# A change to a kernel

A Trainium2 kernel in raw Bass. Each change is traced through the code before it is run; then its result is given, and at the end why.

## The inputs

From the reference program:

~~~python
kernel_name = 'mk_adaln_d1_jaxref_r8_7af9f9'
~~~

The reference program's inputs, by name, type and shape:

~~~text
L0_attn_x: float32 [8, 512, 128]
L0_attn_ln_g: float32 [128]
L0_attn_ln_b: float32 [128]
L0_attn_W_qkv: float32 [128, 384]
L0_attn_b_qkv: float32 [384]
L0_attn_W_gate: float32 [128, 128]
L0_attn_b_gate: float32 [128]
L0_attn_W_proj: float32 [128, 128]
L0_attn_b_proj: float32 [128]
L0_ffn_w12: float32 [8, 512, 128]
L0_ffn_w3: float32 [8, 128, 256]
L0_ffn_gate_w: float32 [8, 128]
L0_c: float32 [8, 128]
L0_wmod: float32 [128, 768]
~~~

## The kernel

This version passes the check below. Parts that the changes do not touch are left out, as marked.

~~~python
import concourse.bass as bass
from concourse import mybir
from contextlib import ExitStack
import math
def adaln_block(nc, x, ln_g, ln_b, w_qkv, b_qkv, w_gate, b_gate, w_proj, b_proj, w12, w3, gate_w, c, wmod, out):
    fp32 = mybir.dt.float32
    f32r = mybir.dt.float32r
    ALU = mybir.AluOpType
    ACT = mybir.ActivationFunctionType
    AX = mybir.AxisListType
    B, T, D = x.shape
    NT = T // 128
    HEADS, DH = 16, D // 16
    E, H2, _ = w12.shape
    H = H2 // 2
    KH = H // 128
    EPS = 1e-5
# ... lines 18 to 20 left out
    SA, CA, GA, SB, CB, GB = range(6)
    M = E * KH
# ... lines 23 to 29 stand in the diff
    ctx = ExitStack()
    with ctx:
        def sb(name, shape, dt=fp32):
            return ctx.enter_context(nc.sbuf_tensor(name, shape, dt))
# ... lines 34 to 37 left out
        x_all = sb("x_all", [128, B * NT, D])
        ident = sb("ident", [128, 128])
        centre = sb("centre", [128, 128])
        mean_w = sb("mean_w", [128, 128])
        headsum = sb("headsum", [128, 128])
# ... lines 43 to 48 left out
        rows = sb("rows", [NROWS, D])
        cols = sb("cols", [128, NROWS])
        silu_c = sb("silu_c", [128, B])
# ... lines 52 to 57 stand in the diff
        mod = sb("mod", [128, 6, B])
        minus_bg = sb("minus_bg", [128, 1])
# ... lines 60 to 77 left out
        hT = two("hT", [128, T])
# ... lines 79 to 84 left out
        xh = sb("xh", [128, T])
        gate = sb("gate", [128, T])
        tk = sb("tk", [128, T])
        uk = sb("uk", [128, T])
        kT = two("kT", [128, T])
        tq = sb("tq", [128, T])
        uq = sb("uq", [128, T])
        qT = two("qT", [128, T])
        v_hi = two("v_hi", [128, T], f32r)
        v_lo = two("v_lo", [128, T], f32r)
        ksum = sb("ksum", [128, T])
        qk = sb("qk", [128, T])
# ... lines 97 to 121 left out
        w12_nat = two("w12_nat", [128, H2 // 128, D])
        w3_nat = two("w3_nat", [128, H])
        w12_hi = sb("w12_hi", [128, E * H2], f32r)
        w12_lo = sb("w12_lo", [128, E * H2], f32r)
        w3_hi = sb("w3_hi", [128, E * H], f32r)
        w3_lo = sb("w3_lo", [128, E * H], f32r)
        h2_hi = two("h2_hi", [128, T], f32r)
        h2_lo = two("h2_lo", [128, T], f32r)
        act_h = [tk, uk] + kT
# ... lines 131 to 141 stand in the diff
            cstats_done cmeanvar_done cvareps_done crstd_done cxn_done cxnT_done h2T_done h2hi_done h2lo_done
            score_p score_done route ratio_done prob_done probT_p probT_done prob_out prob_passed
            p_in0 p_in1 p_in2 p_in3 w12_in0 w12_in1 w3_in0 w3_in1 w12T_p w3T_p w12hi_done w12lo_done w3hi_done w3lo_done
# ... lines 145 to 147 left out
        PRIMED = {"x2T_p", "x2_done", "outT_done", "outT_p",
# ... lines 149 to 152 left out
        def wait(eng, name, count):
            if isinstance(count, int) and count <= 0:
                return
            eng.wait_ge(s[name], count + 1 if name in PRIMED else count)
# ... lines 157 to 165 left out
        def lagged(b, p, i, lag, has_back, has_old, M=M):
# ... lines 167 to 224 left out
        def _(pool):
            pool.memset(sel[:, :, :], 0.0).then_inc(s["ident0"], 1)
            pool.memset(ident[:, :], 0.0).then_inc(s["ident0"], 1)
            pool.memset(headsum[:, :], 1.0).then_inc(s["ident0"], 1)
            pool.wait_ge(s["ident0"], 3)
            pool.affine_select(out=sel[:, :, :].rearrange("p j (h i) -> p j h i", i=DH),
# ... lines 231 to 233 left out
                .then_inc(s["selects"], 1)
            pool.affine_select(out=ident[:, :], in_=ident[:, :], compare_op=ALU.not_equal, fill=1.0, base=0,
                               pattern=[[-1, 128]], channel_multiplier=1).then_inc(s["ident_ready"], 1)
            pool.memset(minus_half[:, :], -0.5).then_inc(s["consts"], 1)
            pool.memset(eps_tiles[:, :], EPS).then_inc(s["consts"], 1)
            pool.memset(euler[:, :], math.e).then_inc(s["consts"], 1)
            pool.memset(mean_w[:, :], 1.0 / D).then_inc(s["consts"], 1)
            hs = headsum[:, :].rearrange("p (h i) -> p h i", i=DH)
            pool.affine_select(out=hs, in_=hs, compare_op=ALU.is_ge, fill=0.0, base=0,
                               pattern=[[-DH, HEADS], [0, DH]], channel_multiplier=1).then_inc(s["selects"], 1)
            pool.wait_ge(s["selects"], 2)
            pool.affine_select(out=hs, in_=hs, compare_op=ALU.is_ge, fill=0.0, base=DH - 1,
                               pattern=[[DH, HEADS], [0, DH]], channel_multiplier=-1).then_inc(s["selects"], 1)
            pool.iota(iota_i[:, :], pattern=[[1, E]], base=0, channel_multiplier=0).then_inc(s["selects"], 1)
            def rstd_of(prefix, f, p):
                wait(pool, f"{prefix}meanvar_done", f + 1)
                wait(pool, f"{prefix}xn_done", f - 1)
                pool.tensor_tensor(vareps[p][:, :], meanvar[p][:, :, 1], eps_tiles[:, 0:NT], ALU.add)\
                    .then_inc(s[f"{prefix}vareps_done"], 1)
                wait(pool, f"{prefix}vareps_done", f + 1)
                pool.tensor_tensor(rstd[p][:, :], vareps[p][:, :], minus_half[:, 0:NT], ALU.pow)\
# ... lines 255 to 261 stand in the diff
                pool.tensor_tensor(first_rstd[:, tokens], first_vareps[:, tokens], minus_half[:, tokens], ALU.pow)\
                    .then_inc(s["rstd1_done"], 1)
            first_rstd_of(slice(0, 2 * NT), 1)
            def front_d(f, fp, i):
                if i == 1:
                    rstd_of("c", f, fp)
                if i == 11:
                    wait(pool, "route", f * LINKS + (DIFF + 1))
                    pool.tensor_tensor(ratio[:, :], euler[:, :], diff[:, :], ALU.pow).then_inc(s["ratio_done"], 1)
# ... lines 271 to 288 stand in the diff
                        wait(pool, "y_p", pb * DH + (pj + 1 - NW))
# ... lines 290 to 301 stand in the diff
            pipelined(pool, step_b)
            def step_d(b, p, has_back, has_front, has_old):
                f, fp = b + 1, 1 - p
                for i in range(M):
                    for pb, pp, pi in lagged(b, p, i, LAG, has_back, has_old):
                        wait(pool, "silu_done", pb * M + (pi + 1))
                        wait(pool, "pup_done", pb * M + (pi + 1))
                        pool.tensor_tensor(act_h[pi % RING][:, :], act_h[pi % RING][:, :], pup[pi % 2][:, :], ALU.mult)\
                            .then_inc(s["hid_done"], 1)
                    if has_front:
                        front_d(f, fp, i)
            pipelined(pool, step_d, lead=False)
        @block.scalar
        def _(act):
# ... lines 316 to 323 left out
            act.wait_ge(s["cols_ready"], 1)
            act.activation(silu_c[:, :], cols[:, C_:C_ + B], ACT.Silu).then_inc(s["siluc"], 1)
            act.wait_ge(s["projp"], 1)
            act.activation(proj_j[:, 0:DH // 2, :], bank[5][:, :].rearrange("p (b d) -> p b d", d=D), ACT.Copy)
            act.activation(proj_j[:, DH // 2:DH, :], bank[6][:, :].rearrange("p (b d) -> p b d", d=D), ACT.Copy)\
# ... lines 329 to 335 stand in the diff
            def front_d(f, fp, i, to):
                if i == 5:
                    wait(act, "cxnT_done", f + 1)
                    wait(act, "h2lo_done", f - 1)
                    wait(act, "score_p", f - 1)
                    act.activation(hT[fp][:, :], to[:, :], ACT.Identity, bias=column(mod[:, SB, :], f),
                                   scale=column(mod[:, CB, :], f)).then_inc(s["h2T_done"], 1)
                if i == 8:
                    wait(act, "h2T_done", f + 1)
                    wait(act, "up_p", (f - 1) * M)
                    act.activation(h2_hi[fp][:, :], hT[fp][:, :], ACT.Copy).then_inc(s["h2hi_done"], 1)
                if i == 15:
                    wait(act, "probT_p", f + 1)
                    wait(act, "prob_out", 16 * f)
                    act.activation(probT[:, :], to[0:E, :], ACT.Copy).then_inc(s["probT_done"], 1)
            def step_b(b, p, has_back, has_front, has_old):
                f, fp = b + 1, 1 - p
                if has_front:
                    act.wait_ge(s["shift_done"], 1 if isinstance(f, int) and f < 2 else 2)
                    wait(act, "xnT_done", f - 1)
                    for t in range(NT):
# ... lines 357 to 367 stand in the diff
                    act.activation(hc[:, :], bank[1][:, :], ACT.Copy).then_inc(s["hc_done"], 1)
                    wait(act, "var_p", f)
                    act.activation(sq[:, :], bank[1][:, :], ACT.Square).then_inc(s["sq_done"], 1)
                    if isinstance(f, int) and f == 0:
# ... lines 372 to 378 stand in the diff
                    wait(act, "expz_done", f + 1)
                    act.activation(expz[:, :], expz[:, :], ACT.Ln, bias=1.0).then_inc(s["softplus_done"], 1)
                if has_back:
                    wait(act, "den_p", b + 1)
                    act.activation(ln_den[:, :], bank[3][:, :], ACT.Ln, bias=eps_col[:, :]).then_inc(s["lnden_done"], 1)
                    wait(act, "lnden_done", b + 1)
                    wait(act, "qn_done", b)
                    act.activation(inv_den[:, :], ln_den[:, :], ACT.Exp, scale=-1.0).then_inc(s["invden_done"], 1)
                if has_front:
                    wait(act, "var_p", f + 1)
                    act.activation(ln_var[:, :], bank[1][:, :], ACT.Ln, bias=eps_col[:, :]).then_inc(s["lnvar_done"], 1)
                    wait(act, "softplus_done", f + 1)
                    wait(act, "gate_done", f)
# ... lines 392 to 407 stand in the diff
                    act.activation(yT[:, :], bank[7][:, :], ACT.Identity, bias=column(ga_bp, b - 1),
                                   scale=column(ga, b - 1)).then_inc(s["yT_done"], 1)
                if has_front:
                    act.wait_ge(s["setup_v"], 1)
                    wait(act, "v_p", f + 1)
                    wait(act, "vrep_p", f * DH - DH)
# ... lines 414 to 421 stand in the diff
            act.wait_ge(s["vrep_p"], B * DH)
            def step_d(b, p, has_back, has_front, has_old):
                f, fp = b + 1, 1 - p
                for i in range(M):
                    for pb, pp, pi in lagged(b, p, i, LAG, has_back, has_old):
                        wait(act, "up_p", pb * M + (pi + 1))
                        wait(act, "hidlo_done", pb * M + (pi + 1 - RING))
                        act.activation(act_h[pi % RING][:, :], bank[pi % 2 * 2][:, :], ACT.Silu)\
                            .then_inc(s["silu_done"], 1)
                    for pb, pp, pi in lagged(b, p, i, LAG + 2, has_back, has_old):
                        wait(act, "hid_done", pb * M + (pi + 1))
                        wait(act, "down_p", pb * M + (pi + 1 - RING))
                        act.activation(hid_hi[pi % RING][:, :], act_h[pi % RING][:, :], ACT.Copy)\
                            .then_inc(s["hidhi_done"], 1)
                    if i == LAG + 4 and has_old:
                        wait(act, "down_p", b * M)
                        wait(act, "outT_p", b - 1)
                        act.activation(yT[:, :], bank[4 + (1 - p)][:, :], ACT.Copy, scale=column(gb, b - 1))\
                            .then_inc(s["outT_done"], 1)
                    if has_front:
                        front_d(f, fp, i, bank[6])
            pipelined(act, step_d, lead=False)
# ... lines 444 to 454 stand in the diff
            def shift(tokens, n):
                dve.wait_ge(s["rstd1_done"], n)
# ... lines 457 to 495 stand in the diff
                for t in range(NT):
                    last = dve.bn_stats(stats[fp][:, t, :], x_all[:, bass.ds(f * NT + t, 1), :])
                last.then_inc(s[f"{prefix}stats_done"], 1)
# ... lines 499 to 501 left out
                for t in range(NT):
                    last = dve.bn_aggr(meanvar[fp][:, t, :], stats[fp][:, t, :])
                last.then_inc(s[f"{prefix}meanvar_done"], 1)
            def normalise(b, p, meanvar, rstd):
                for t in range(NT):
                    last = dve.tensor_scalar(xn[p][:, t, :], x_all[:, bass.ds(b * NT + t, 1), :],
                                             meanvar[:, t, 0:1], rstd[:, t:t + 1], ALU.subtract, ALU.mult)
                return last
# ... lines 510 to 516 stand in the diff
                    .then_inc(s["w3lo_done"], 1)
            full = [128, NT, E]
# ... lines 519 to 527 left out
            def first_max(scores, best, index, onehot):
                return [lambda: dve.tensor_reduce(best[:, :], scores[:, :, :], AX.X, ALU.max),
                        lambda: dve.tensor_tensor(rank[:, :, :], scores[:, :, :], wide(best), ALU.is_lt),
                        lambda: dve.scalar_tensor_tensor(rank[:, :, :], rank[:, :, :], float(E), each, ALU.mult,
                                                         ALU.add),
# ... lines 533 to 545 left out
            def front_d(f, fp, i, to):
                if i == 0:
                    batch_stats("c", f, fp)
                if i == 3:
                    wait(dve, "crstd_done", f + 1)
                    wait(dve, "cxnT_done", f - 1)
                    normalise(f, fp, meanvar[fp], rstd[fp]).then_inc(s["cxn_done"], 1)
                if i == 12:
                    wait(dve, "h2hi_done", f + 1)
                    wait(dve, "up_p", (f - 1) * M)
                    dve.tensor_tensor(h2_lo[fp][:, :], hT[fp][:, :], h2_hi[fp][:, :].bitcast(fp32),
                                      ALU.subtract).then_inc(s["h2lo_done"], 1)
                if i == 7:
                    wait(dve, "score_p", f + 1)
                    wait(dve, "route", f * LINKS)
                    dve.tensor_copy(score[:, :, :], to[:, 0:NT * E].rearrange("p (n e) -> p n e", e=E))\
                        .then_inc(s["score_done"], 1)
                    wait(dve, "score_done", f + 1)
                n = {7: (0, 2), 8: (2, 5), 9: (5, 8), 10: (8, 10), 11: (10, 12), 13: (12, 15), 14: (15, 18)}.get(i)
                if n:
                    route(f, n[0], routing[n[0]:n[1]])
# ... lines 567 to 575 stand in the diff
                            .then_inc(s["kv_done"], 1)
                        wait(dve, "kv_done", pb * DH + (pj + 1))
                        wait(dve, "qkvj_done", pb * DH + (pj + 1 - 2))
# ... lines 579 to 624 stand in the diff
            wait(dve, "q_done", B)
            wait(dve, "qkvj_done", B * DH)
            def step_d(b, p, has_back, has_front, has_old):
                f, fp = b + 1, 1 - p
                for i in range(M):
                    for pb, pp, pi in lagged(b, p, i, LAG, has_back, has_old):
                        e = pi // KH
                        wait(dve, "up_p", pb * M + (pi + 1))
                        wait(dve, f"p_in{e % RING}", pb * 32 + 16 * (e // RING + 1))
                        wait(dve, "hid_done", pb * M + (pi + 1 - 2))
                        dve.tensor_tensor(pup[pi % 2][:, :], bank[pi % 2 * 2 + 1][:, :], batch(prob_row, e % RING),
                                          ALU.mult).then_inc(s["pup_done"], 1)
                    for pb, pp, pi in lagged(b, p, i, LAG + 3, has_back, has_old):
                        wait(dve, "hidhi_done", pb * M + (pi + 1))
                        wait(dve, "down_p", pb * M + (pi + 1 - 2))
                        dve.tensor_tensor(hid_lo[pi % 2][:, :], act_h[pi % RING][:, :],
                                          hid_hi[pi % RING][:, :].bitcast(fp32), ALU.subtract)\
# ... lines 642 to 644 left out
                    if i == LAG + 7 and has_old:
                        wait(dve, "outT_p", b)
                        dve.wait_ge(s["stored"], 16 * b)
                        dve.tensor_tensor(out_sb[1 - p], bank[7][:, :].rearrange("p (n d) -> p n d", d=D),
                                          tiles(x_all, b - 1), ALU.add).then_inc(s["res_done"], 1)
            pipelined(dve, step_d, lead=False)
        @block.tensor
        def _(pe):
# ... lines 653 to 655 left out
            for j in range(DH):
                last = pe.matmul(bank[5 + j // 4][:, j % 4 * D:(j % 4 + 1) * D], sel[:, j, :], wproj_sb[:, :],
                                 start=True, stop=True)
            last.then_inc(s["projp"], 1)
            pe.wait_ge(s["small_in"], 16 * 7)
            pe.wait_ge(s["ident_ready"], 1)
            pe.transpose(bank[0][:, 0:NROWS], rows[:, :], ident[0:NROWS, 0:NROWS]).then_inc(s["cols_p"], 1)
            pe.wait_ge(s["siluc"], 1)
            pe.wait_ge(s["wmod_in"], 16)
            for ch in range(6):
                last = pe.matmul(bank[1][:, ch * B:(ch + 1) * B], wmod_sb[:, ch * D:(ch + 1) * D], silu_c[:, :],
                                 start=True, stop=True)
            last.then_inc(s["modp"], 1)
            def transposes(prefix, b, p, to):
                wait(pe, f"{prefix}xn_done", b + 1)
                for t in range(NT):
                    last = pe.transpose(to[:, t * 128:(t + 1) * 128], xn[p][:, t, :], ident[:, :])
                last.then_inc(s[f"{prefix}xnT_done"], 1)
            def v_columns(b, p, j):
                pe.wait_ge(s["projj"], 1)
                wait(pe, "vlo_done", b + 1)
                wait(pe, "kv_done", b * DH + (j + 1 - 2))
                pe.matmul(bank[5 + j % 2][:, :], sel_r[:, j, :], v_hi[p][:, :], start=True, stop=False)
                pe.matmul(bank[5 + j % 2][:, :], sel_r[:, j, :], v_lo[p][:, :], start=False, stop=True)\
# ... lines 680 to 684 left out
                pe.matmul(bank[7][:, :], proj_j[:, j, :], qkv_j[j % NW][:, :], start=(j == 0), stop=(j == DH - 1))\
                    .then_inc(s["y_p"], 1)
# ... lines 687 to 694 stand in the diff
                                        ident[:, :])
                last.then_inc(s["w3T_p"], 1)
            def front_d(f, fp, i, to):
                if i == 4:
                    wait(pe, "probT_done", f)
                    transposes("c", f, fp, to)
                if i == 6:
                    wait(pe, "h2T_done", f + 1)
                    for t in range(NT):
                        last = pe.matmul(to[:, t * E:(t + 1) * E], hT[fp][:, t * 128:(t + 1) * 128],
                                         cols[:, GW_:GW_ + E], start=True, stop=True)
                    last.then_inc(s["score_p"], 1)
                if i == 15:
                    wait(pe, "route", (f + 1) * LINKS)
                    for t in range(NT):
                        last = pe.transpose(to[0:E, t * 128:(t + 1) * 128], prob[:, t, :], ident[:, :])
                    last.then_inc(s["probT_p"], 1)
            def step_b(b, p, has_back, has_front, has_old):
                f, fp = b + 1, 1 - p
                for j in range(DH):
                    for pb, pp, pj in lagged_j(b, p, j, LAG_J - 1, has_back, has_old):
                        v_columns(pb, pp, pj)
# ... lines 717 to 736 stand in the diff
                            for ch in range(3):
# ... lines 738 to 768 stand in the diff
                        for t in range(NT):
                            last = pe.transpose(bank[1][:, t * 128:(t + 1) * 128], yT[:, t * 128:(t + 1) * 128],
                                                ident[:, :])
                        last.then_inc(s["x2T_p"], 1)
# ... lines 773 to 782 stand in the diff
            wait(pe, "tk_done", B)
            wait(pe, "tq_done", B)
            wait(pe, "kv_done", B * DH)
            wait(pe, "yT_done", B)
            wait(pe, "vlo_done", B)
            def step_d(b, p, has_back, has_front, has_old):
                f, fp = b + 1, 1 - p
                for i in range(M):
                    for pb, pp, pi in lagged(b, p, i, LAG, has_back, has_old):
                        e, k = pi // KH, pi % KH
                        if pi == 0:
                            wait(pe, "probT_done", pb + 1)
                            wait(pe, "w12lo_done", E)
                            wait(pe, "w3lo_done", E)
                            wait(pe, "h2lo_done", pb + 1)
                        wait(pe, "silu_done", pb * M + (pi + 1 - 2))
                        wait(pe, "pup_done", pb * M + (pi + 1 - 2))
                        for half in range(2):
# ... lines 801 to 804 left out
                            last = pe.matmul(o, w12_lo[:, w], h2_hi[pp][:, :], start=False, stop=True)
                        last.then_inc(s["up_p"], 1)
                    for pb, pp, pi in lagged(b, p, i, LAG + 4, has_back, has_old):
                        wait(pe, "hidlo_done", pb * M + (pi + 1))
# ... lines 809 to 816 left out
                    if i == LAG + 6 and has_old:
                        wait(pe, "outT_done", b)
                        wait(pe, "res_done", b - 1)
                        for t in range(NT):
                            last = pe.transpose(bank[7][:, t * 128:(t + 1) * 128], yT[:, t * 128:(t + 1) * 128],
# ... lines 822 to 849 left out
~~~

## The check

Each version is built for the chip and then run in the instruction-level simulator with its race detector on. The run must end, and the outputs must be finite and agree with the reference within bounds. A version can fail by a data race, a semaphore race, a deadlock, NaN or inf, wrong values, a read of memory that it has not written, or a refusal by the build. The simulator fills memory that was never written with NaN and refuses most reads of bytes that still belong to an earlier tile. The race detector takes semaphore waits and drains, with what follows from them, as order. Queue order serves between TensorE's matmuls and transposes, except in the row-tile case below; on another engine it does not order a compute instruction's write after an earlier compute instruction's read, whatever the distance. It also counts as data races, when nothing orders them, two engines on one PSUM bank and 32-partition quadrant, reads included; two matmuls from different row tiles of one tiling mode into one bank and quadrant; and two Pool instructions in which different Q7 cores both read or both write the same 16 partitions, the cores being counted from each operand's start partition. A wait on an engine's compute instruction covers its earlier compute instructions. Most reads of SBUF or PSUM bytes last written under another tensor's name are refused, padding included.

## Change 1, to the kernel above

~~~diff
--- before.py
+++ after.py
@@ -23,7 +23,7 @@
     DIFF = 11
     LINKS = 18
     FRONT_D = [[0], [1], [2, 3], [4], [5, 6], [7, 8], [9], [10, 11], [12], [13], [14], [15], [], [], [], []]
-    LAG_J = 4
+    LAG_J = 5
     LAG = 3
     RING = 4
     prob_dram = nc.dram_tensor("prob_scratch", (B, E, T), fp32).ap()
@@ -52,6 +52,11 @@
         wmod_sb = sb("wmod_sb", [128, 6 * D])
         wqkv_sb = sb("wqkv_sb", [128, 3 * D])
         wqkv_g = sb("wqkv_g", [128, 3 * D])
+        wqkv_hi = sb("wqkv_hi", [128, 3 * D], f32r)
+        wqkv_lo = sb("wqkv_lo", [128, 3 * D], f32r)
+        wgate_hi = sb("wgate_hi", [128, D], f32r)
+        wgate_lo = sb("wgate_lo", [128, D], f32r)
+        centre_r = sb("centre_r", [128, 128], f32r)
         wgate_sb = sb("wgate_sb", [128, D])
         wproj_sb = sb("wproj_sb", [128, D])
         bias_qkv = sb("bias_qkv", [128, 3])
@@ -131,11 +136,12 @@
         pup = [tq, uq]
         hid_hi = v_hi + v_lo
         hid_lo = two("hid_lo", [128, T], f32r)
+        hT_hi, hT_lo, xh_hi, xh_lo = h2_hi[1], h2_lo[1], hid_lo[0], hid_lo[1]
         out_sb = [t[:, :].rearrange("p (n d) -> p n d", d=D) for t in kvsum]
         bank = [ctx.enter_context(nc.psum_tensor(f"bank{n}", [128, 512], fp32)) for n in range(8)]
         names = """x_first x_rest small_in wqkv_in wgate_in wproj_in wmod_in
-            ident0 ident_ready consts selects cols_p cols_ready siluc modp setup_v biasp projp projj wsetup
-            stats1_done meanvar1_done vareps1_done rstd1_done xn_done xnT_done hT_done hc_p z_p hc_done sg_done expz_done softplus_done shift_done
+            ident0 ident_ready consts selects cols_p cols_ready siluc modp setup_v biasp projp projj wsetup wgate_split
+            stats1_done meanvar1_done vareps1_done rstd1_done xn_done xnT_done hT_done hc_p z_p hc_done sg_done expz_done softplus_done shift_done hThi_done hTlo_done xhhi_done xhlo_done
             sq_done var_p lnvar_done rstd2_done gm_p lngm_done invgm_done xh_done gate_done k_p v_p q_p
             tk_done uk_done k_done tq_done uq_done q_done vhi_done vlo_done ksum_done qk_done den_p lnden_done
             invden_done qn_done vrep_p kv_done kvsum_done qkvj_done y_p yT_done x2T_p x2_done
@@ -255,7 +261,7 @@
                     .then_inc(s[f"{prefix}rstd_done"], 1)
             pool.wait_ge(s["consts"], 4)
             def first_rstd_of(tokens, n):
-                pool.wait_ge(s["meanvar1_done"], n)
+                pool.wait_ge(s["meanvar1_done"], 1 if n == 1 else 3)
                 pool.tensor_tensor(first_vareps[:, tokens], first_meanvar[:, tokens, 1], eps_tiles[:, tokens], ALU.add)\
                     .then_inc(s["vareps1_done"], 1)
                 pool.wait_ge(s["vareps1_done"], n)
@@ -271,18 +277,20 @@
             def step_b(b, p, has_back, has_front, has_old):
                 f, fp = b + 1, 1 - p
                 for j in range(DH):
-                    if j == 2 and has_back:
+                    if j == 3 and isinstance(f, int) and f == 1:
+                        first_rstd_of(slice(2 * NT, B * NT), 2)
+                    if j == 3 and has_back:
                         wait(pool, "ksum_done", b + 1)
                         wait(pool, "q_done", b + 1)
                         wait(pool, "den_p", b)
                         pool.tensor_tensor(qk[:, :], ksum[:, :], qT[p][:, :], ALU.mult).then_inc(s["qk_done"], 1)
-                    if j == 4 and has_back:
+                    if j == 5 and has_back:
                         wait(pool, "invden_done", b + 1)
                         pool.tensor_tensor(qn[p][:, :], qT[p][:, :], inv_den[:, :], ALU.mult)\
                             .then_inc(s["qn_done"], 1)
-                    if j == 4 and has_front:
+                    if j == 5 and has_front:
                         wait(pool, "rstd2_done", f + 1)
-                        wait(pool, "q_p", f)
+                        wait(pool, "xhlo_done", f)
                         pool.tensor_tensor(xh[:, :], hc[:, :], rstd2[:, :], ALU.mult).then_inc(s["xh_done"], 1)
                     for pb, pp, pj in lagged_j(b, p, j, LAG_J, has_back, has_old):
                         wait(pool, "kvsum_done", pb * DH + (pj + 1))
@@ -290,12 +298,10 @@
                         wait(pool, "qn_done", pb + 1)
                         pool.tensor_tensor(qkv_j[pj % NW][:, :], kvsum[pj % 2][:, :], qn[pp][:, :], ALU.mult)\
                             .then_inc(s["qkvj_done"], 1)
-                    if j == 4 and has_front:
+                    if j == 5 and has_front:
                         wait(pool, "invgm_done", f + 1)
                         wait(pool, "tq_done", f)
                         pool.tensor_tensor(gate[:, :], sg[:, :], inv_gm[:, :], ALU.mult).then_inc(s["gate_done"], 1)
-                        if isinstance(f, int) and f == 0:
-                            first_rstd_of(slice(2 * NT, B * NT), 2)
                     if not has_front:
                         for i in FRONT_D[j if has_back else DH + j]:
                             front_d(0, 0, i)
@@ -329,7 +335,7 @@
                 .then_inc(s["projj"], 1)
             def prepare(e):
                 wait(act, "w12T_p", e + 1)
-                act.activation(w12_hi[:, bass.ds(e * H2, H2)], bank[3][:, :], ACT.Copy).then_inc(s["w12hi_done"], 1)
+                act.activation(w12_hi[:, bass.ds(e * H2, H2)], bank[0][:, :], ACT.Copy).then_inc(s["w12hi_done"], 1)
                 wait(act, "w3T_p", e + 1)
                 act.activation(w3_hi[:, bass.ds(e * H, H)], bank[4][:, 0:H], ACT.Copy)\
                     .then_inc(s["w3hi_done"], 1)
@@ -357,11 +363,17 @@
                         last = act.activation(xn[fp][:, t, :], x_all[:, bass.ds(f * NT + t, 1), :], ACT.Identity,
                                               bias=column(first_shift, f * NT + t), scale=column(first_rstd, f * NT + t))
                     last.then_inc(s["xn_done"], 1)
-                    act.wait_ge(s["wsetup"], 7)
+                    act.wait_ge(s["wsetup"], 8)
                     wait(act, "xnT_done", f + 1)
                     wait(act, "z_p", f - 1)
                     act.activation(hT[fp][:, :], bank[0][:, :], ACT.Identity, bias=column(mod[:, SA, :], f),
                                    scale=column(mod[:, CA, :], f)).then_inc(s["hT_done"], 1)
+                if has_front:
+                    wait(act, "hT_done", f + 1)
+                    wait(act, "z_p", f)
+                    act.activation(hT_hi[:, :], hT[fp][:, :], ACT.Copy).then_inc(s["hThi_done"], 1)
+                if has_back:
+                    prepare(b)
                 if has_front:
                     wait(act, "hc_p", f + 1)
                     wait(act, "xh_done", f)
@@ -372,7 +384,7 @@
                         act.add_instruction(mybir.InstLoadActFuncSet(
                             name=nc.get_next_instruction_name(), act_func_set_id=LN_EXP_SET,
                             engine=mybir.EngineType.Activation))
-                        act.wait_ge(s["wsetup"], 8)
+                        act.wait_ge(s["wsetup"], 9)
                     wait(act, "z_p", f + 1)
                     act.activation(expz[:, :], bank[2][:, :], ACT.Exp, bias=minus_bg[:, :], scale=-1.0)\
                         .then_inc(s["expz_done"], 1)
@@ -392,16 +404,18 @@
                     act.activation(sg[:, :], expz[:, :], ACT.Exp, scale=-1.0).then_inc(s["sg_done"], 1)
                     wait(act, "lnvar_done", f + 1)
                     act.activation(rstd2[:, :], ln_var[:, :], ACT.Exp, scale=-0.5).then_inc(s["rstd2_done"], 1)
-                if has_back:
-                    prepare(b)
                 if has_front:
                     wait(act, "gm_p", f + 1)
                     act.activation(ln_gm[:, :], bank[0][:, :], ACT.Ln, bias=eps_col[:, :]).then_inc(s["lngm_done"], 1)
                     wait(act, "lngm_done", f + 1)
                     act.activation(inv_gm[:, :], ln_gm[:, :], ACT.Exp, scale=-1.0).then_inc(s["invgm_done"], 1)
                 if not has_front:
-                    for i in range(6) if has_back else [M - 1]:
-                        front_d(0, 0, i, bank[0])
+                    for i in range(10) if has_back else [M - 1]:
+                        front_d(0, 0, i, bank[2])
+                if has_front:
+                    wait(act, "xh_done", f + 1)
+                    wait(act, "q_p", f)
+                    act.activation(xh_hi[:, :], xh[:, :], ACT.Copy).then_inc(s["xhhi_done"], 1)
                 if has_old:
                     wait(act, "y_p", b * DH)
                     wait(act, "x2T_p", b - 1)
@@ -414,8 +428,8 @@
                     act.activation(v_hi[fp][:, :], bank[4][:, :], ACT.Identity, bias=bias_qkv[:, 2:3])\
                         .then_inc(s["vhi_done"], 1)
                 if has_back and not has_front:
-                    for i in range(6, M - 1):
-                        front_d(0, 0, i, bank[0])
+                    for i in range(10, M - 1):
+                        front_d(0, 0, i, bank[2])
             pipelined(act, step_b)
             act.wait_ge(s["uk_done"], B)
             act.wait_ge(s["kv_done"], B * DH)
@@ -444,11 +458,11 @@
         @block.vector
         def _(dve):
             prime(dve, "x2_done", "res_done")
-            def statistics(tokens):
+            def statistics(tokens, n):
                 for t in tokens:
                     last = dve.bn_stats(first_stats[:, t, :], x_all[:, t, :])
                 last.then_inc(s["stats1_done"], 1)
-                dve.wait_ge(s["stats1_done"], 1 if tokens[0] == 0 else 2)
+                dve.wait_ge(s["stats1_done"], n)
                 for t in tokens:
                     last = dve.bn_aggr(first_meanvar[:, t, :], first_stats[:, t, :])
                 last.then_inc(s["meanvar1_done"], 1)
@@ -457,39 +471,51 @@
                 dve.scalar_tensor_tensor(first_shift[:, tokens], first_meanvar[:, tokens, 0], -1.0,
                                          first_rstd[:, tokens], ALU.mult, ALU.mult).then_inc(s["shift_done"], 1)
             dve.wait_ge(s["x_first"], 16)
-            statistics(range(0, 2 * NT))
+            statistics(range(0, 2 * NT), 1)
             shift(slice(0, 2 * NT), 1)
             dve.memset(eps_col[:, :], EPS).then_inc(s["wsetup"], 1)
             dve.wait_ge(s["cols_p"], 1)
             dve.tensor_copy(cols[:, :], bank[0][:, 0:NROWS]).then_inc(s["cols_ready"], 1)
             dve.wait_ge(s["ident_ready"], 1)
             dve.tensor_scalar(centre[:, :], ident[:, :], -1.0 / D, 1.0, ALU.add, ALU.mult).then_inc(s["wsetup"], 1)
+            dve.wait_ge(s["wsetup"], 2)
+            dve.tensor_copy(centre_r[:, :], centre[:, :]).then_inc(s["wsetup"], 1)
             dve.wait_ge(s["selects"], 4)
             dve.tensor_copy(sel_r[:, :, :], sel[:, :, :]).then_inc(s["wsetup"], 1)
             dve.tensor_copy(iota_e[:, :], iota_i[:, :]).then_inc(s["wsetup"], 1)
             dve.wait_ge(s["modp"], 1)
             dve.tensor_copy(mod[:, :, :], bank[1][:, 0:6 * B].rearrange("p (c b) -> p c b", b=B)).then_inc(s["wsetup"], 1)
-            dve.wait_ge(s["wsetup"], 5)
+            dve.wait_ge(s["wsetup"], 6)
             for ch in (CA, CB):
                 dve.tensor_scalar(mod[:, ch, :], mod[:, ch, :], 1.0, None, ALU.add).then_inc(s["wsetup"], 1)
             dve.tensor_scalar(minus_bg[:, :], cols[:, BG_:BG_ + 1], -1.0, None, ALU.mult).then_inc(s["wsetup"], 1)
+            dve.wait_ge(s["wgate_in"], 16)
+            dve.tensor_copy(wgate_hi[:, :], wgate_sb[:, :]).then_inc(s["wgate_split"], 1)
+            dve.wait_ge(s["wgate_split"], 1)
+            dve.tensor_tensor(wgate_lo[:, :], wgate_sb[:, :], wgate_hi[:, :].bitcast(fp32), ALU.subtract)\
+                .then_inc(s["wgate_split"], 1)
             g_raw = mod[:, GA:GB + 1:GB - GA, :]
             dve.tensor_scalar(g_sign[:, :, :], g_raw, 0.0, 2.0, ALU.is_ge, ALU.mult).then_inc(s["wsetup"], 1)
-            dve.wait_ge(s["wsetup"], 9)
+            dve.wait_ge(s["wsetup"], 10)
             dve.scalar_tensor_tensor(g_abs[:, :, :], g_sign[:, :, :], -1.0, g_raw, ALU.add, ALU.mult)\
                 .then_inc(s["wsetup"], 1)
-            dve.wait_ge(s["wsetup"], 10)
+            dve.wait_ge(s["wsetup"], 11)
             dve.tensor_scalar(g_abs[:, :, :], g_abs[:, :, :], 0.25, None, ALU.max).then_inc(s["wsetup"], 1)
-            dve.wait_ge(s["wsetup"], 11)
+            dve.wait_ge(s["wsetup"], 12)
             dve.scalar_tensor_tensor(g_ab[:, :, :], g_sign[:, :, :], -1.0, g_abs[:, :, :], ALU.add, ALU.mult)\
                 .then_inc(s["wsetup"], 1)
-            dve.wait_ge(s["wsetup"], 12)
+            dve.wait_ge(s["wsetup"], 13)
             dve.tensor_scalar(ga_bp[:, :], ga, cols[:, BP_:BP_ + 1], None, ALU.mult).then_inc(s["wsetup"], 1)
             dve.wait_ge(s["wqkv_in"], 16)
             dve.tensor_scalar(wqkv_g[:, :], wqkv_sb[:, :], cols[:, G_:G_ + 1], None, ALU.mult).then_inc(s["wsetup"], 1)
             dve.wait_ge(s["biasp"], 1)
             dve.tensor_tensor(bias_qkv[:, :], bank[4][:, 0:3], cols[:, BQ_:BQ_ + 3], ALU.add).then_inc(s["wsetup"], 1)
-            dve.wait_ge(s["wsetup"], 15)
+            dve.wait_ge(s["wsetup"], 16)
+            dve.tensor_copy(wqkv_hi[:, :], wqkv_g[:, :]).then_inc(s["wsetup"], 1)
+            dve.wait_ge(s["wsetup"], 17)
+            dve.tensor_tensor(wqkv_lo[:, :], wqkv_g[:, :], wqkv_hi[:, :].bitcast(fp32), ALU.subtract)\
+                .then_inc(s["wsetup"], 1)
+            dve.wait_ge(s["wsetup"], 18)
             dve.memset(stats[0][:, :, :], 0.0).then_inc(s["setup_v"], 1)
             dve.wait_ge(s["setup_v"], 1)
             def batch_stats(prefix, f, fp):
@@ -510,7 +536,7 @@
             def prepare(e):
                 w, w3 = bass.ds(e * H2, H2), bass.ds(e * H, H)
                 wait(dve, "w12hi_done", e + 1)
-                dve.tensor_tensor(w12_lo[:, w], bank[3][:, :], w12_hi[:, w].bitcast(fp32), ALU.subtract)\
+                dve.tensor_tensor(w12_lo[:, w], bank[0][:, :], w12_hi[:, w].bitcast(fp32), ALU.subtract)\
                     .then_inc(s["w12lo_done"], 1)
                 wait(dve, "w3hi_done", e + 1)
                 dve.tensor_tensor(w3_lo[:, w3], bank[4][:, 0:H], w3_hi[:, w3].bitcast(fp32), ALU.subtract)\
@@ -567,9 +593,6 @@
             def step_b(b, p, has_back, has_front, has_old):
                 f, fp = b + 1, 1 - p
                 for j in range(DH):
-                    if j == 0 and has_front and isinstance(f, int) and f == 0:
-                        dve.wait_ge(s["x_rest"], 16)
-                        statistics(range(2 * NT, B * NT))
                     for pb, pp, pj in lagged_j(b, p, j, LAG_J, has_back, has_old):
                         wait(dve, "vrep_p", pb * DH + (pj + 1))
                         dve.tensor_tensor(kv[pj % 2], bank[5 + pj % 2][:, :], kT[pp][:, :], ALU.mult)\
@@ -579,46 +602,59 @@
                         dve.tensor_tensor_scan(kvsum[pj % 2][:, :], kv[pj % 2], kv[pj % 2], 0.0,
                                                ALU.add, ALU.bypass).then_inc(s["kvsum_done"], 1)
                     if j == 0 and has_back:
+                        wait(dve, "k_p", b + 1)
+                        wait(dve, "gate_done", b + 1)
+                        dve.scalar_tensor_tensor(tk[:, :], bank[3][:, :], bias_qkv[:, 1:2], gate[:, :],
+                                                 ALU.add, ALU.mult).then_inc(s["tk_done"], 1)
+                        wait(dve, "tk_done", b + 1)
+                        dve.scalar_tensor_tensor(uk[:, :], tk[:, :], 0.0, tk[:, :], ALU.max, ALU.mult)\
+                            .then_inc(s["uk_done"], 1)
+                    if j == 1 and has_back:
                         wait(dve, "q_p", b + 1)
                         dve.scalar_tensor_tensor(tq[:, :], bank[2][:, :], bias_qkv[:, 0:1], gate[:, :],
                                                  ALU.add, ALU.mult).then_inc(s["tq_done"], 1)
+                        wait(dve, "uk_done", b + 1)
+                        dve.tensor_scalar(kT[p][:, :], uk[:, :], EPS, None, ALU.add).then_inc(s["k_done"], 1)
+                        wait(dve, "tq_done", b + 1)
+                        dve.scalar_tensor_tensor(uq[:, :], tq[:, :], 0.0, tq[:, :], ALU.max, ALU.mult)\
+                            .then_inc(s["uq_done"], 1)
+                    if j == 2 and has_front:
+                        wait(dve, "hThi_done", f + 1)
+                        wait(dve, "z_p", f)
+                        dve.tensor_tensor(hT_lo[:, :], hT[fp][:, :], hT_hi[:, :].bitcast(fp32), ALU.subtract)\
+                            .then_inc(s["hTlo_done"], 1)
+                    if j == 2 and has_back:
                         wait(dve, "k_done", b + 1)
                         wait(dve, "qk_done", b)
                         dve.tensor_tensor_scan(ksum[:, :], kT[p][:, :], kT[p][:, :], 0.0, ALU.add, ALU.bypass)\
                             .then_inc(s["ksum_done"], 1)
-                    if j == 1 and has_back:
-                        wait(dve, "tq_done", b + 1)
-                        dve.scalar_tensor_tensor(uq[:, :], tq[:, :], 0.0, tq[:, :], ALU.max, ALU.mult)\
-                            .then_inc(s["uq_done"], 1)
                         wait(dve, "uq_done", b + 1)
                         wait(dve, "qn_done", b)
                         dve.tensor_scalar(qT[p][:, :], uq[:, :], EPS, None, ALU.add).then_inc(s["q_done"], 1)
-                    if j == 5 and has_back:
+                    if j == 3 and has_back:
+                        wait(dve, "vhi_done", b + 1)
+                        dve.scalar_tensor_tensor(v_lo[p][:, :], bank[4][:, :], bias_qkv[:, 2:3],
+                                                 v_hi[p][:, :].bitcast(fp32), ALU.add, ALU.subtract)\
+                            .then_inc(s["vlo_done"], 1)
+                    if j == 3 and isinstance(f, int) and f < 2:
+                        dve.wait_ge(s["x_rest"], 16)
+                        statistics(range((2 + 3 * f) * NT, (5 + 3 * f) * NT), 2 + f)
+                    if j == 4 and has_back:
                         prepare(b)
-                        if isinstance(b, int) and b == 0:
-                            shift(slice(2 * NT, B * NT), 2)
                     if j == 6 and has_front:
-                        wait(dve, "k_p", f + 1)
-                        wait(dve, "gate_done", f + 1)
-                        dve.scalar_tensor_tensor(tk[:, :], bank[3][:, :], bias_qkv[:, 1:2], gate[:, :],
-                                                 ALU.add, ALU.mult).then_inc(s["tk_done"], 1)
-                        wait(dve, "tk_done", f + 1)
-                        dve.scalar_tensor_tensor(uk[:, :], tk[:, :], 0.0, tk[:, :], ALU.max, ALU.mult)\
-                            .then_inc(s["uk_done"], 1)
-                    if j == 7 and has_front:
-                        wait(dve, "vhi_done", f + 1)
-                        dve.scalar_tensor_tensor(v_lo[fp][:, :], bank[4][:, :], bias_qkv[:, 2:3],
-                                                 v_hi[fp][:, :].bitcast(fp32), ALU.add, ALU.subtract)\
-                            .then_inc(s["vlo_done"], 1)
-                        wait(dve, "uk_done", f + 1)
-                        dve.tensor_scalar(kT[fp][:, :], uk[:, :], EPS, None, ALU.add).then_inc(s["k_done"], 1)
+                        wait(dve, "xhhi_done", f + 1)
+                        wait(dve, "q_p", f)
+                        dve.tensor_tensor(xh_lo[:, :], xh[:, :], xh_hi[:, :].bitcast(fp32), ALU.subtract)\
+                            .then_inc(s["xhlo_done"], 1)
+                    if j == 6 and isinstance(b, int) and b == 0:
+                        shift(slice(2 * NT, B * NT), 2)
                     if j == 7 and has_old:
                         wait(dve, "x2T_p", b)
                         dve.tensor_tensor(tiles(x_all, b - 1), bank[1][:, :].rearrange("p (n d) -> p n d", d=D),
                                           tiles(x_all, b - 1), ALU.add).then_inc(s["x2_done"], 1)
                     if not has_front:
                         for i in FRONT_D[j if has_back else DH + j]:
-                            front_d(0, 0, i, bank[0])
+                            front_d(0, 0, i, bank[2])
             pipelined(dve, step_b)
             wait(dve, "x2_done", B)
             dve.sem_inc(s["stored"], 16)
@@ -687,8 +723,9 @@
             def prepare(e, q):
                 wait(pe, f"w12_in{q}", 8 * (e - q) + 16)
                 for a in range(H2 // 128):
-                    last = pe.transpose(bank[3][:, a * 128:(a + 1) * 128], w12_nat[q][:, a, :], ident[:, :])
+                    last = pe.transpose(bank[0][:, a * 128:(a + 1) * 128], w12_nat[q][:, a, :], ident[:, :])
                 last.then_inc(s["w12T_p"], 1)
+                wait(pe, "vlo_done", e + 1)
                 wait(pe, f"w3_in{q}", 8 * (e - q) + 16)
                 for k in range(KH):
                     last = pe.transpose(bank[4][:, k * 128:(k + 1) * 128], w3_nat[q][:, k * 128:(k + 1) * 128],
@@ -717,20 +754,6 @@
                     if j == 1 and has_front:
                         wait(pe, "lngm_done", f)
                         transposes("", f, fp, bank[0])
-                    if j == 3 and has_back:
-                        wait(pe, "qk_done", b + 1)
-                        wait(pe, "tk_done", b + 1)
-                        pe.matmul(bank[3][:, :], headsum[:, :], qk[:, :], start=True, stop=True)\
-                            .then_inc(s["den_p"], 1)
-                    if j == 2 and has_front:
-                        wait(pe, "hT_done", f + 1)
-                        wait(pe, "x2_done", b - 1)
-                        pe.matmul(bank[1][:, :], centre[:, :], hT[fp][:, :], start=True, stop=True)\
-                            .then_inc(s["hc_p"], 1)
-                        pe.wait_ge(s["wgate_in"], 16)
-                        wait(pe, "tq_done", f)
-                        pe.matmul(bank[2][:, :], wgate_sb[:, :], hT[fp][:, :], start=True, stop=True)\
-                            .then_inc(s["z_p"], 1)
                         if isinstance(f, int) and f == 0:
                             pe.wait_ge(s["wqkv_in"], 16)
                             pe.wait_ge(s["cols_ready"], 1)
@@ -738,31 +761,52 @@
                                 last = pe.matmul(bank[4][:, ch:ch + 1], wqkv_sb[:, ch * D:(ch + 1) * D],
                                                  cols[:, LB_:LB_ + 1], start=True, stop=True)
                             last.then_inc(s["biasp"], 1)
-                    if j == 4 and has_back:
-                        wait(pe, "lnden_done", b + 1)
-                        wait(pe, "vlo_done", b + 1)
+                    if j == 3 and has_back:
+                        if has_front:
+                            wait(pe, "hT_done", f + 1)
+                        else:
+                            wait(pe, "lngm_done", B)
                         prepare(b, p)
                     if j == 3 and has_front:
+                        wait(pe, "hThi_done", f + 1)
+                        wait(pe, "x2_done", b - 1)
+                        pe.matmul(bank[1][:, :], centre_r[:, :], hT_hi[:, :], start=True, stop=False)
+                        wait(pe, "hTlo_done", f + 1)
+                        pe.matmul(bank[1][:, :], centre_r[:, :], hT_lo[:, :], start=False, stop=True)\
+                            .then_inc(s["hc_p"], 1)
+                        pe.wait_ge(s["wgate_split"], 2)
+                        wait(pe, "tq_done", f)
+                        pe.matmul(bank[2][:, :], wgate_hi[:, :], hT_hi[:, :], start=True, stop=False)
+                        pe.matmul(bank[2][:, :], wgate_lo[:, :], hT_hi[:, :], start=False, stop=False)
+                        pe.matmul(bank[2][:, :], wgate_hi[:, :], hT_lo[:, :], start=False, stop=True)\
+                            .then_inc(s["z_p"], 1)
+                    if j == 4 and has_back:
+                        wait(pe, "qk_done", b + 1)
+                        wait(pe, "tk_done", b + 1)
+                        pe.matmul(bank[3][:, :], headsum[:, :], qk[:, :], start=True, stop=True)\
+                            .then_inc(s["den_p"], 1)
+                    if j == 4 and has_front:
                         wait(pe, "sq_done", f + 1)
                         pe.matmul(bank[1][:, :], mean_w[:, :], sq[:, :], start=True, stop=True)\
                             .then_inc(s["var_p"], 1)
-                    if j == 4 and has_front:
+                    if j == 5 and has_front:
                         wait(pe, "sg_done", f + 1)
+                        wait(pe, "w12lo_done", f)
                         pe.matmul(bank[0][:, :], mean_w[:, :], sg[:, :], start=True, stop=True)\
                             .then_inc(s["gm_p"], 1)
-                    if j == 5 and has_front:
+                    if j == 7 and has_front:
                         pe.wait_ge(s["setup_v"], 1)
-                        wait(pe, "xh_done", f + 1)
-                        wait(pe, "w12lo_done", f)
-                        pe.matmul(bank[3][:, :], wqkv_g[:, D:2 * D], xh[:, :], start=True, stop=True)\
-                            .then_inc(s["k_p"], 1)
+                        wait(pe, "xhhi_done", f + 1)
+                        wait(pe, "xhlo_done", f + 1)
+                        wait(pe, "lnden_done", f)
                         wait(pe, "w3lo_done", f)
-                        pe.matmul(bank[4][:, :], wqkv_g[:, 2 * D:3 * D], xh[:, :], start=True, stop=True)\
-                            .then_inc(s["v_p"], 1)
-                    if j == 6 and has_front:
-                        pe.matmul(bank[2][:, :], wqkv_g[:, 0:D], xh[:, :], start=True, stop=True)\
-                            .then_inc(s["q_p"], 1)
-                    if j == 6 and has_old:
+                        for to, ch, name in ((bank[3], 1, "k_p"), (bank[4], 2, "v_p"), (bank[2], 0, "q_p")):
+                            w = slice(ch * D, (ch + 1) * D)
+                            pe.matmul(to[:, :], wqkv_hi[:, w], xh_hi[:, :], start=True, stop=False)
+                            pe.matmul(to[:, :], wqkv_lo[:, w], xh_hi[:, :], start=False, stop=False)
+                            pe.matmul(to[:, :], wqkv_hi[:, w], xh_lo[:, :], start=False, stop=True)\
+                                .then_inc(s[name], 1)
+                    if j == 7 and has_old:
                         wait(pe, "yT_done", b)
                         if has_front:
                             wait(pe, "lnvar_done", f + 1)
@@ -773,10 +817,10 @@
                     for pb, pp, pj in lagged_j(b, p, j, LAG_J + 2, has_back, has_old):
                         project(pb, pj)
                     if not has_front:
-                        if has_back and j == 0:
-                            wait(pe, "lngm_done", B)
+                        if has_back and j == 3:
+                            wait(pe, "tq_done", B)
                         for i in FRONT_D[j if has_back else DH + j]:
-                            front_d(0, 0, i, bank[0])
+                            front_d(0, 0, i, bank[2])
             pipelined(pe, step_b)
             wait(pe, "lnden_done", B)
             wait(pe, "x2_done", B)
~~~

### Trace

1. The diff, in order.
- `LAG_J` 4 to 5.
- New SBUF: `wqkv_hi/lo`, `wgate_hi/lo`, `centre_r`.
- Aliases `hT_hi, hT_lo, xh_hi, xh_lo = h2_hi[1], h2_lo[1], hid_lo[0], hid_lo[1]`; new semaphores `wgate_split`, `hThi_done`, `hTlo_done`, `xhhi_done`, `xhlo_done`.
- Pool: second `first_rstd_of` at j=3 of f=1; qk at j=3; qn, xh and gate at j=5.
- ACT: w12 split from bank 0, `hT_hi`, earlier `prepare`, `xh_hi`, early front_d through bank 2, range(10).
- DVE: statistics in three parts, `wsetup` renumbered, splits, tk/uk/kT/vlo moved into the back part.
- PE: w12T to bank 0, biasp at j=1, f32r hc/z/k/v/q, x2T at j=7.

2. Does `wsetup` still match its waits? DVE increments: eps 1, centre 2, centre_r 3, sel_r 4, iota_e 5, mod 6, CA/CB 7 and 8, minus_bg 9, g_sign 10, g_abs 11, max 12, g_ab 13, ga_bp 14, wqkv_g 15, bias 16, wqkv_hi 17, wqkv_lo 18. Waits 2, 6, 10, 11, 12, 13, 16, 17, 18 each cover their operand; ACT's 8 and 9 cover mod and minus_bg. Only DVE increments it, so no semaphore race.

3. Does setup close a cycle? DVE waits `biasp` before `setup_v`. PE issues it at f=0, j=1, after transposes needing `xn_done` 1, which needs `shift_done` 1, issued earlier by DVE. `wgate_split` comes before it and is waited at 2 by z. No cycle.

4. Statistics, with B=8 and NT tiles per batch: ranges 0..2NT, then f=0 (2NT..5NT, n=2) and f=1 (5NT..8NT, n=3). Pool waits `meanvar1_done` 3 at j=3 of f=1, and DVE reaches its j=3 there after `vhi_done` 1, already due from the f=0 step. `shift(..., 2)` runs at DVE j=6, before ACT's `shift_done` 2 at f=2. The slices are all covered.

5. Bank 0 in step b: transposes after `lngm_done` f; ACT reads for hT; PE waits `hT_done` f+1, then w12T; ACT splits, DVE subtracts after `w12hi_done`; gm waits `w12lo_done` f, which is b+1. At b=7 the wait is `lngm_done` 8. Every reader precedes the next writer.

6. Banks 1 to 4.
- Bank 3: k at j=7 waits `lnden_done` f; den at j=4 waits `tk_done` b+1.
- Bank 4: w3T waits `vlo_done` e+1, v waits `w3lo_done` f; at f=0 `setup_v` covers the bias read.
- Bank 2: z waits `tq_done` f; q follows `xhhi_done`, and ACT issued that copy after reading z for expz.
- Bank 1: hc waits `x2_done` b-1, and `hThi_done` f+1 lies behind ACT's earlier ln_var. x2T waits `lnvar_done` f+1.
The Trainium skill's PSUM page makes shared bank and quadrant access a collision even between reads; the ACT and DVE reads of banks 0 and 4 are chained by hi-done waits.

7. The early route through bank 2 at b=7: PE at j=3 waits `tq_done` 8 before the transposes, h2T reads after `cxnT_done`, scores wait `h2T_done`. Up-matmuls of step D first use banks 0 to 3 after `probT_done`, `w12lo_done` E and `w3lo_done` E. Could PE block? h2T comes after ln_den on ACT, needing `den_p` 8; PE issues den at j=4 ahead of front item 6. No block.

8. Does a single `hT_hi` survive double use? ACT writes it after `z_p` f, so PE has finished the previous hc and z, and that z waited `hTlo_done`. DVE's `hT_lo` waits `z_p` f also. `hT[fp]` is rewritten after `z_p` f-1, which reaches the DVE read two batches earlier. `xh_hi` and `xh_lo` wait `q_p` f; xh itself waits `xhlo_done` f, and that DVE operation waited for `xhhi_done`. All closed.

9. Aliases at the phase change: early front_d has fp=0, so it writes `h2_hi[0]` and `h2_lo[0]`, not index 1. `h2_hi[1]` is written first at f=1 by ACT, past `z_p` 8. `h2_lo[1]` follows `h2hi_done` 2. `hid_lo` is written by DVE, which waited `q_p` 8 for tq and `xhhi_done` 8. The same tensor names hold the bytes, so no stale-name read.

10. Middle trip for deadlock, b=3, f=4. With lag 4 for v_columns, PE handles old pj 4..7 at j=0..3 and new pj 0 at j=4, needing `vlo_done` 4 from DVE j=3. PE j=3: w12T, waits vlo (DVE j=2 needs only `hThi_done`, issued by ACT before `prepare`), w3T, hc, z. ACT: prepare, hc, sq, exp, ln_den (den at PE j=4), ln_var, sg, rstd2, then ln_gm (PE j=5, after DVE's prepare at j=4), xh_hi. Pool j=5 produces xh before qkvj 0. DVE j=6 first does kv 1, then `xh_lo`; PE j=7 needs kv 1, then `xhlo_done`. No engine waits on something queued behind its own dependent.

11. The y ring: project lag 7 gives pj 7 of the old batch at j=6. ACT's yT waits `y_p` b*DH, reachable then. PE j=7 waits `yT_done` b in x2T before project pj 0 overwrites bank 7. At b=8, x2T comes at j=7 after pj 7 at j=6. The order holds. The body of `lagged_j` and NW are left out; the distance between qkvj and y stays 2.

12. DVE write-after-read on the same queue after the move. tk is rewritten after `uk_done`; uk after the previous `k_done` wait at j=2; tq after `uq_done`. uq is read by the qT operation: pool's qk waited `q_done`, and DVE waited that batch's `qkvj_done`. kT[p]: its readers two batches back are covered by `kv_done` and the chain through pool's ksum wait. v_lo[p]: the vrep waits cover it. gate: pool waits `tq_done`, later than tk on the same queue. None left open.

13. Pool same-engine pairs: `vareps1_done` waited at n before pow. qn[p] reuse is behind the `y_p` waits. gate and sg: ACT waits `gate_done` f.

14. Numbers: centre entries -1/128 and 127/128 are short binary fractions, so rounding in `centre_r` loses nothing. Weight products keep hi·hi, lo·hi and hi·lo, dropping lo·lo only. Each group starts with start=True and ends before its reader. Operands are f32r on both sides and outputs are 512 fp32 columns, one bank.

15. Space: growth is 4,608 bytes per partition; the large printed tensors (x_all 16 KiB, expert weights 48 KiB, many 2 KiB tiles) leave the total short of about 208 KiB as far as it can be formed.

16. The riskiest new access is DVE's `hT_lo` write and read against ACT's next `hT_hi`; `wait(act, "z_p", f)`, with z behind `hTlo_done`, closes it. No fault was found; the remaining doubt is in left-out lines and in small rounding that could move a routing choice. The forecast is a pass.

Verdict before the run: it passes the check (chance of passing: 85 in 100).

### Result

The version passed the check.

## Why change 1 passed

A near version deadlocked:

~~~text
DeadlockException: Deadlock detected!
simulate(): machine quiescent with 24 timeline(s) still parked — deadlock:
  core 0 I-1918: parked on SemWait { wait: SyncWait { sync_type: semaphore, id: 116, ant_name: Some("s_biasp"), wait_mode: sem_ge_imm, wait_value: Some(1), wait_reg: None }, receive_overhead_ns: 7 }
  core 0 I-334: parked on SemWait { wait: SyncWait { sync_type: semaphore, id: 142, ant_name: Some("s_rstd2_done"), wait_mode: sem_ge_imm, wait_value: Some(1), wait_reg: None }, receive_overhead_ns: 35 }
[cut]
~~~

From that version to this one:

~~~diff
--- before.py
+++ after.py
@@ -755,4 +755,11 @@
                         wait(pe, "lngm_done", f)
                         transposes("", f, fp, bank[0])
+                        if isinstance(f, int) and f == 0:
+                            pe.wait_ge(s["wqkv_in"], 16)
+                            pe.wait_ge(s["cols_ready"], 1)
+                            for ch in range(3):
+                                last = pe.matmul(bank[4][:, ch:ch + 1], wqkv_sb[:, ch * D:(ch + 1) * D],
+                                                 cols[:, LB_:LB_ + 1], start=True, stop=True)
+                            last.then_inc(s["biasp"], 1)
                     if j == 3 and has_back:
                         if has_front:
@@ -774,11 +781,4 @@
                         pe.matmul(bank[2][:, :], wgate_hi[:, :], hT_lo[:, :], start=False, stop=True)\
                             .then_inc(s["z_p"], 1)
-                        if isinstance(f, int) and f == 0:
-                            pe.wait_ge(s["wqkv_in"], 16)
-                            pe.wait_ge(s["cols_ready"], 1)
-                            for ch in range(3):
-                                last = pe.matmul(bank[4][:, ch:ch + 1], wqkv_sb[:, ch * D:(ch + 1) * D],
-                                                 cols[:, LB_:LB_ + 1], start=True, stop=True)
-                            last.then_inc(s["biasp"], 1)
                     if j == 4 and has_back:
                         wait(pe, "qk_done", b + 1)
~~~

The likeliest break was a cycle between setup and the first step. DVE must pass `dve.wait_ge(s["biasp"], 1)` before it enters `step_b`, and only there, at j == 2, does it issue `hT_lo` and raise `hTlo_done`. The hc group now contains `wait(pe, "hTlo_done", f + 1)`, so PE cannot get past it at f = 0 until DVE has finished setup.

What keeps it right is `last.then_inc(s["biasp"], 1)` at j == 1, ahead of that wait. At f = 0 its predecessors are the first transposes, `wqkv_in` and `cols_ready`. The transposes need `shift_done` 1, which DVE raises before its `biasp` wait.

In the near version the bias matmuls stood after the z group at j == 3. DVE waited for `biasp`, and PE, before issuing it, waited for `hTlo_done` from a later DVE instruction. The message shows one instruction parked on `s_biasp` at 1, likely DVE's, and one on `s_rstd2_done` at 1, likely Pool's xh product, starved downstream. The PE wait is not in the printed part of the message. The rule comes from the code: an instruction behind an unmet wait in its engine's stream cannot raise the semaphore on which that wait depends.

On a chip. No chip run of this version is shown, and a pass in the simulator leaves that open.

The trace in hindsight. The forecast was right. Step 3 decided it: it placed `biasp` at j=1 and followed its inputs back to `shift_done` 1. It did not name `hTlo_done`, the wait that makes this placement necessary, and step 16 put the main risk elsewhere.

Step 10 is false in "DVE j=2 needs only `hThi_done`": the j == 2 blocks also wait for `z_p` f, `k_done`, `qk_done` b, `uq_done` and `qn_done` b. In the middle trip these rest on earlier work, so its conclusion stands.

Steps 10 and 11 lean on the left-out body of `lagged_j`; steps 4, 7 and 9 take B=8, which the printed ranges imply. The pass settles the left-out lines and the rounding doubt for the simulator's inputs.

To carry over. When a change adds a wait on another engine's main-loop output, list what the waiting engine issues after it and check that the other engine's setup, which comes before that loop, waits for none of it.
